# A change to a kernel

A Trainium2 kernel in raw Bass. Each change is traced through the code before it is run; then its result is given, and at the end why.

## The inputs

From the reference program:

~~~python
kernel_name = 'mk_cond_resid_d4_seqx_r4_582bd2'
~~~

The reference program's inputs, by name, type and shape:

~~~text
x: float32 [16, 256, 256]
condB_tauraws: float32 [16]
cond_256: float32 [16, 64]
condB_bn2: float32 [16]
cond_1024: float32 [16, 256]
itok_B_0_2: int32 [16]
fside_Bx8_0: float32 [16, 8]
condB_sharedgateprob: float32 [16]
itok_B_0_7: int32 [16]
L0_cond_tau_ctx: float32 []
L0_cond_Wg: float32 [256, 512]
L0_cond_bg: float32 [256]
L0_cond_Wn1: float32 [64, 256]
L0_cond_bn1: float32 [64]
L0_cond_Wsoma: float32 [256, 256]
L0_cond_bsoma: float32 [256]
L0_cond_Wtemp: float32 [256, 256]
L0_cond_btemp: float32 [256]
L0_cond_Wout: float32 [256, 256]
L0_cond_gamma: float32 [256]
L0_cond_beta: float32 [256]
L1_cond_W1: float32 [256, 64]
L1_cond_b1: float32 [64]
L1_cond_v: float32 [64]
L2_cond_Wg: float32 [8, 256, 1024]
L2_cond_Wu: float32 [8, 256, 1024]
L2_cond_Wd: float32 [8, 1024, 256]
L2_cond_Sg: float32 [256, 1024]
L2_cond_Su: float32 [256, 1024]
L2_cond_Sd: float32 [1024, 256]
L3_cond_W1: float32 [256, 1024]
L3_cond_b1: float32 [1024]
L3_cond_W2: float32 [1024, 192]
L3_cond_b2: float32 [192]
L3_cond_We: float32 [8, 1024, 64]
L3_cond_be: float32 [8, 64]
~~~

## The kernel

This version passes the check below. Parts that the changes do not touch are left out, as marked.

~~~python
from contextlib import ExitStack
import concourse.bass as bass
from concourse import mybir
P = 128
B, S, D = 16, 256, 256
T = B * S
DH = D // P
BB = 2
BT = BB * S
NBLK = T // BT
ND = 16
NE, F = 8, 1024
FC = F // P
PART, NSH = 64, 192
A = 64
HEAD = NE + 1
JOIN = [0, 9, 16, 20, 26, 30, 36, 40]
LAST = [j + NE for j in JOIN]
def members(k):
    return [b for b in range(NBLK) if JOIN[b] <= k <= LAST[b]]
HEAD_RUN = [k + 1 for k in LAST]
HEAD_RUN[-2] = HEAD_RUN[-1]
RUNS = []
# ... lines 24 to 27 left out
WSLOTS = 9
WROW = DH * P * 2 + D
NRAW = 3
LAG = 12.0
HROW = DH * P + NSH
FIRST_CUT = 23
BEHIND = 20
PIECES = 47
PRE = 7
NPRE = BB * PRE
PARTS = [(u, k) for u in range(NPRE) for k in range(4)]
EARLY = {29: 0, 32: 1, 37: 2, 43: 3}
DEPTH = 3
NACC = 4
NEG = -1e30
STEPS, CHUNKS = [], []
# ... lines 44 to 47 left out
UPS, CLOSES = [], []
# ... lines 49 to 51 left out
FIRST_USE = {n: min(i for i, st in enumerate(STEPS) if st[3] == n) for n in range(len(CHUNKS))}
LAST_USE = {n: max(i for i, st in enumerate(STEPS) if st[3] == n) for n in range(len(CHUNKS))}
FINAL_EXPERT = [max(i for i, st in enumerate(STEPS) if st[1] == b and st[0] != HEAD) for b in range(NBLK)]
FINAL_HEAD = [max(i for i, st in enumerate(STEPS) if st[1] == b) for b in range(NBLK)]
FIRST_PAIR = [min(i for i, st in enumerate(STEPS) if st[1] == b) for b in range(NBLK)]
def cut_after(n):
    return LAST_USE[n - WSLOTS] if n >= WSLOTS else None
def side_cost(b, j):
    if 7 <= j < 7 + ND:
        return 2.1
    if b == 0 and j in (1, 26, 30, 32, 45):
        return 0.0
    return {0: 1.3, 5: 1.0, 34: 1.7, 36: 1.4, 42: 1.5, 24: 0.0, 25: 0.0, 29: 0.0, 37: 0.0, 43: 0.0}.get(j, 0.7)
def step_budget(i):
    return 2.4 if FIRST_USE[STEPS[i][3]] == i else 3.4
ON_PE = {2, 3, 4, 5, 27, 31, 33, 38, 39, 41, 44, 46} | set(range(7, 7 + ND))
def order():
# ... lines 69 to 79 left out
        for _ in range((1 if j < 12 and s == 0 else 2) if 7 <= j < 7 + ND else 0):
# ... lines 81 to 103 left out
    res = {0: BB}
# ... lines 105 to 109 left out
    def piece():
        b, s, j = rest[made[0]]
        made[0] += 1
        out.append(("side", b, s, j))
        if j == PIECES - 1:
            res[b] = res.get(b, 0) + 1
        return side_cost(b, j)
    def back():
        i = queue.pop(0)
        out.append(("back", i))
        backs.add(i)
# ... lines 121 to 136 left out
    def pace(i):
        need = {b: sum(side_cost(x, j) for x, _, j in rest[made[0]:ready[b] + 1]) for b in range(NBLK)}
        given, most = 0.0, 0.0
        for k in range(i, len(STEPS)):
            if FIRST_PAIR[STEPS[k][1]] == k:
                most = max(most, need[STEPS[k][1]] / max(1.0, given - 18.0))
            given += step_budget(k)
        return min(1.1, most)
# ... lines 145 to 190 left out
                    credit -= piece()
                for n in range(begun, cut):
                    out.append(("cut_lo", n))
    out.append(("late", queue[-1]))
    while queue:
        back()
    return out
SIDE_PE = (["h1", "soma", "mod", "gate"] + [f"mix{d}" for d in range(ND)]
           + ["tgate", "proj", "var", "attn", "score", "xT", "probT", "pooled"])
SIDE_ACT = (["x_hi", "ctx_hi", "h1", "soma", "mod", "gate", "alpha",
             "t_hi", "tgate", "p_hi", "sq", "q_hi", "cen", "std", "attn", "exp", "xT", "probT"])
SIDE_DVE = (["ctx", "x_lo", "ctx_lo", "mod", "mod_hi", "modpair", "gated"]
            + [f"{what}{d}" for d in range(ND) for what in ("mul", "scan")]
            + ["t_lo", "prod", "p_lo", "q_lo", "rstd", "norm", "affine", "x1", "score",
               "max", "top", "xT_lo", "den", "rden", "prob", "probT_lo", "res"])
SIDE_POOL = [f"add{d}" for d in range(1, ND)]
SPLITS = {"x_hi", "ctx_hi", "t_hi", "p_hi", "q_hi", "x_lo", "ctx_lo", "t_lo", "p_lo", "q_lo", "xT_lo", "probT_lo"}
def stages_in(stages, s, b):
    if 1 <= b <= PRE and stages is not SIDE_DVE:
        return [x for x in stages if x not in ("h1", "soma", "mod")]
    if b:
        return stages
    plain = [x for x in stages if x not in SPLITS and not (s and x == "alpha")]
    if s == 0 and "soma" in plain:
        plain.remove("soma")
        plain.insert(plain.index("mix1" if "mix1" in plain else "alpha") + 1, "soma")
    return plain
def at(stages, s, b, name):
    return sum(len(stages_in(stages, s, x)) for x in range(b)) + stages_in(stages, s, b).index(name) + 1
SETUP_DVE = ["memsets", "mean", "alpha1", "alpha", "blmax", "bltop", "small", "row_sum", "blsum", "blend", "bias",
             "lo0", "lo4", "lo8"]
SETUP_POOL = ["row_mean", "centred", "typ", "t0", "t1", "t2", "cnt0", "cnt1", "sg", "ex", "row", "rows",
              "onehot"]
SETUP_ACT = ["tau", "blexp0", "blexp1", "hi0", "hi4", "hi8"]
def residual_stack_kernel(nc, xT, chunks, head_chunks, sidew, vec128, w64, penalties, ident, we_rows,
# ... lines 226 to 228 left out
    ALU, ACT = mybir.AluOpType, mybir.ActivationFunctionType
    AX = mybir.AxisListType.X
    ctx = ExitStack()
    with ctx:
        def sb(name, shape, dt=fp32):
            return ctx.enter_context(nc.sbuf_tensor(name, shape, dt))
        def sem(name):
            return ctx.enter_context(nc.semaphore(name))
        spots = []
        def cut_slot(name, i):
            spots.append(-(-nc.sbuf_base // 32) * 32)
            return sb(f"{name}{i}", [P, WROW], f32r)
# ... lines 241 to 248 left out
        def hidden(name, i):
            hid_spots.append(-(-nc.sbuf_base // 32) * 32)
            return sb(f"{name}{i}", [P, BT], f32r)
# ... lines 252 to 255 left out
        ema = [sb(f"ema{s}", [P, DH, S]) for s in range(BB)]
        gated = [sb(f"gated{s}", [P, DH, S]) for s in range(BB)]
        temporal = [sb(f"temporal{s}", [P, DH, S]) for s in range(BB)]
        trace = [[sb(f"trace{s}_{i}", [P, DH, S]) for i in range(3)] for s in range(BB)]
        soma = [sb(f"soma{s}", [P, DH, S]) for s in range(BB)]
        small = [sb(f"small{s}", [P, S]) for s in range(BB)]
        mod_pair = [sb(f"mod_pair{s}", [P, S], f32r) for s in range(BB)]
        stat = [sb(f"stat{s}", [P, S]) for s in range(BB)]
        one_hi = [sb(f"one_hi{s}", [P, DH, S], f32r) for s in range(BB)]
        one_lo = [sb(f"one_lo{s}", [P, DH, S], f32r) for s in range(BB)]
        two_hi = [sb(f"two_hi{s}", [P, DH, S], f32r) for s in range(BB)]
        two_lo = [sb(f"two_lo{s}", [P, DH, S], f32r) for s in range(BB)]
        free = spots[len(EARLY):WSLOTS] + spots[WSLOTS + len(EARLY):]
        pre_x = [nc.alloc_sbuf_tensor_at(f"pre_x{i}", [P, DH, S], fp32, offset=at_) for i, at_ in enumerate(free)]
        pre_soma = [nc.alloc_sbuf_tensor_at(f"pre_soma{i}", [P, DH * S], fp32, offset=at_)
# ... lines 271 to 273 left out
        soma_rows = nc.dram_tensor("soma_rows", (NPRE, P, DH * S), fp32, kind="Internal").ap()
        mod_rows = nc.dram_tensor("mod_rows", (NPRE, ND, S), fp32, kind="Internal").ap()
        top = [sb(f"top{s}", [P, 2]) for s in range(BB)]
        den = [sb(f"den{s}", [P, 2]) for s in range(BB)]
        NSPLIT = 10 * D + 2 * A
# ... lines 279 to 281 left out
        parts = acc[3][:, 1, S:S + 6 * B].rearrange("p (n b j) -> p n b j", n=3, b=B)
        def weight(at_, halves, width):
            plain = acc[at_ // (4 * D)][:].rearrange("p h t -> p (h t)")[:, at_ % (4 * D):at_ % (4 * D) + halves * width]
            return [t.rearrange("p (k e) -> p k e", k=halves) for t in (
                side_hi[:, at_:at_ + halves * width], side_lo[:, at_:at_ + halves * width], plain)]
# ... lines 287 to 308 left out
        alpha = sb("alpha", [P, ND + 1])
# ... lines 310 to 323 left out
        bank = [ctx.enter_context(nc.psum_tensor(f"bank{i}", [P, 512], fp32)) for i in range(6)]
        ps_gate, ps_up, ps_side = bank[0:2], bank[2:4], bank[4:6]
        ps_both = [p[:].rearrange("p (h t) -> p h t", h=2) for p in ps_side]
        lead_gate, lead_alpha, lead_mix = ps_up[1][:].rearrange("p (h t) -> p h t", h=2), ps_up[0], ps_gate
        ps_out = ctx.enter_context(nc.psum_tensor("ps_out", [P, DH, BT], fp32))
# ... lines 329 to 331 left out
        s_x = [[sem(f"x_in{s}_{i}") for i in range(2)] for s in range(BB)]
        s_we = [sem(f"we_in{i}") for i in range(2 * BB)]
        s_pen = [sem(f"penalty_in{s}") for s in range(BB)]
        s_prex = [sem(f"pre_x_in{i}") for i in range(len(pre_x))]
        s_store = [sem(f"pre_out{i}") for i in range(3)]
        s_back = [sem(f"pre_back{s}") for s in range(BB)]
        s_y = [sem(f"y_out{i}") for i in range(NACC)]
        su_dve, su_act, su_pe, su_pool = (sem(f"setup_{n}") for n in ("dve", "act", "pe", "pool"))
        l_pe, l_act, l_dve, l_pool = ([sem(f"lane{s}_{n}") for s in range(BB)] for n in ("pe", "act", "dve", "pool"))
        pre_pe, pre_act = sem("pre_pe"), sem("pre_act")
        s_wlo, s_whi, s_rhi, s_rlo = sem("w_lo"), sem("w_hi"), sem("res_hi"), sem("res_lo")
        s_gate, s_up, s_act, s_hid = sem("gate"), sem("up"), sem("activated"), sem("hidden")
        s_hhi, s_hlo, s_down, s_acc = sem("hidden_hi"), sem("hidden_lo"), sem("down"), sem("acc")
        s_half, s_acc0 = sem("down_half"), sem("acc_half")
        ORDER = order()
        SPLIT_AT = {}
# ... lines 348 to 350 left out
        HEAD_CUT = {}
# ... lines 352 to 354 left out
        def f(t):
            return t.bitcast(fp32)
        def su(stages, name):
            return stages.index(name) + 1
        def pe_at(s, b, name):
            return at(SIDE_PE, s, b, name)
        def act_at(s, b, name):
            return at(SIDE_ACT, s, b, name)
        def dve_at(s, b, name):
            return at(SIDE_DVE, s, b, name)
        def pool_at(s, b, name):
            return at(SIDE_POOL, s, b, name)
        def x_at(b):
            return 16 * (b // 2 + 1)
# ... lines 369 to 372 left out
        def _(sp):
            def load_x(b, s):
                q = b * BB + s
                sp.dma_start(x_in[s][b % 2][:], x_blk[:, :, q * S:(q + 1) * S]).then_inc(s_x[s][b % 2], 16)
            def fetch(n):
                if n >= len(CHUNKS):
                    return
                e, b, c = CHUNKS[n]
                if n >= NRAW:
                    sp.wait_ge(s_wlo, n - NRAW + 1)
                raw = w_raw[n % NRAW]
                if e == HEAD:
                    sp.dma_start(raw[:, 0:HROW], head_chunks[c]).then_inc(s_raw[n % NRAW], 16)
                else:
                    sp.dma_start(raw[:], chunks[e, c]).then_inc(s_raw[n % NRAW], 16)
            def load_pre(u):
                q = BB + u
                sp.dma_start(pre_x[u % len(pre_x)][:], x_blk[:, :, q * S:(q + 1) * S]).then_inc(s_prex[u % len(pre_x)], 16)
            def pre(u, k):
                if k == 2:
                    sp.wait_ge(pre_act, 3 * u + 2)
                    sp.dma_start(soma_rows[u], pre_soma[u % 3][:]).then_inc(s_store[u % 3], 16)
                elif k == 3:
                    sp.wait_ge(pre_act, 3 * u + 3)
                    sp.dma_start(mod_rows[u], pre_mod[u % 3][0:ND, :]).then_inc(s_store[u % 3], 16)
                    if u + len(pre_x) < NPRE:
                        load_pre(u + len(pre_x))
            def pre_back(b, s):
                u = (b - 1) * BB + s
                sp.wait_ge(l_dve[s], dve_at(s, b, "ctx"))
                sp.wait_ge(s_store[u % 3], 32 * (u // 3 + 1))
                sp.dma_start(soma[s][:].rearrange("p h t -> p (h t)"), soma_rows[u]).then_inc(s_back[s], 16)
                sp.dma_start(stat[s][0:ND, :], mod_rows[u]).then_inc(s_back[s], 16)
            load_x(0, 0)
            for i in (2, 0):
                sp.dma_start(stage[i], sidew[:, 4 * D * i:min(4 * D * (i + 1), NSPLIT)]).then_inc(s_sidew[i], 16)
            load_x(0, 1)
            sp.dma_start(stage[1], sidew[:, 4 * D:8 * D]).then_inc(s_sidew[1], 16)
            sp.dma_start(typ_i[:], types.partition_broadcast(P)).then_inc(s_route, 16)
            sp.dma_start(ge[:], gates.partition_broadcast(P)).then_inc(s_route, 16)
            sp.dma_start(sg[:, 0, :], shared_gate.partition_broadcast(P)).then_inc(s_route, 16)
            sp.dma_start(ex_i[:], experts.partition_broadcast(P)).then_inc(s_route, 16)
            sp.dma_start(be_sb, be_pad[:]).then_inc(s_late, 16)
            sp.dma_start(wa1_t[:].rearrange("p k a -> p (k a)"), sidew[:, NSPLIT:NSPLIT + 2 * P]).then_inc(s_late, 16)
            sp.dma_start(idn[:], ident[:]).then_inc(s_late, 16)
            for u in range(min(NPRE, len(pre_x))):
                load_pre(u)
# ... lines 420 to 446 left out
        def _(pe):
            mm = nc.tensor.matmul
            def plain_sum(out, pairs):
                for i, (w, x) in enumerate(pairs):
                    last = mm(out, w, x, start=i == 0, stop=i == len(pairs) - 1)
                return last
            def exact_sum(out, quads, start=True, stop=True, lone=True):
                for i, (wh, wl, xh, xl) in enumerate(quads):
                    end = stop and i == len(quads) - 1
                    mm(out, wh, xl, start=start and i == 0, stop=False, skip_group_check=not lone)
                    mm(out, wl, xh, start=False, stop=False, skip_group_check=not lone)
                    last = mm(out, wh, xh, start=False, stop=end, skip_group_check=not lone)
                return last
            def project(both, w, b, xs, halves=range(DH)):
                for h in halves:
                    c = slice(h * P, (h + 1) * P)
                    if b == 0:
                        last = plain_sum(both[:, h, :], [(w[2][:, k, c], x[0]) for k, x in enumerate(xs)])
                    else:
                        last = exact_sum(both[:, h, :], [(w[0][:, k, c], w[1][:, k, c], *x) for k, x in enumerate(xs)])
                return last
            def side(b, s, j):
# ... lines 469 to 492 left out
                elif j == 4:
                    if lead:
                        pe.wait_ge(s_sidew[0], 16)
                        pe.wait_ge(l_dve[s], dve_at(s, b, "ctx"))
                        project(lead_gate, wg, b, one + two, [0])
                    if b == 0:
                        pe.wait_ge(s_vec, 32)
                    pe.wait_ge(l_act[s], act_at(s, b, "h1" if lead else "soma"))
                    mm(ps[:, 0:S], wn2, sm[:], start=True, stop=True).then_inc(l_pe[s], 1)
                elif j == 5:
                    if b == 0:
                        pe.wait_ge(s_sidew[0], 16)
                        pe.wait_ge(l_dve[s], dve_at(s, b, "ctx"))
                    else:
                        pe.wait_ge(l_dve[s], dve_at(s, b, "ctx_lo"))
                    if lead:
                        last = project(lead_gate, wg, b, one + two, [1])
                    else:
                        if not ahead:
                            pe.wait_ge(l_act[s], act_at(s, b, "mod"))
                        last = project(both, wg, b, one + two)
                    last.then_inc(l_pe[s], 1)
                elif 7 <= j < 7 + ND:
                    d = j - 7
                    if d == 0:
                        if not lead:
                            pe.wait_ge(l_act[s], act_at(s, b, "alpha" if b else "gate"))
                        pe.wait_ge(l_dve[s], dve_at(s, b, "modpair"))
                        if b == 0:
                            pe.wait_ge(su_dve, su(SETUP_DVE, "small"))
                    elif not lead:
                        pe.wait_ge(l_dve[s], dve_at(s, b, f"scan{d - 1}" if b else f"mul{d - 1}"))
                    elif d > 1:
                        pe.wait_ge(l_dve[s], dve_at(s, b, f"mul{d - 2}"))
                    mm((lead_mix[d % 2] if lead else ps)[:, 0:S], sel[:, d:d + 1].broadcast_to([P, P]), mod_pair[s][:],
                       start=True, stop=True).then_inc(l_pe[s], 1)
                elif j == 27:
                    pe.wait_ge(l_dve[s], dve_at(s, b, f"scan{ND - 1}" if b == 0 else "t_lo"))
                    if b == 0:
                        pe.wait_ge(l_pool[s], pool_at(s, b, f"add{ND - 1}"))
                        pe.wait_ge(l_act[s], act_at(s, b, "soma"))
                    project(both, wtemp, b, tk).then_inc(l_pe[s], 1)
                elif j == 31:
                    pe.wait_ge(l_dve[s], dve_at(s, b, "prod" if b == 0 else "p_lo"))
                    pe.wait_ge(l_act[s], act_at(s, b, "tgate"))
                    if b == 0:
                        pe.wait_ge(su_pool, su(SETUP_POOL, "centred"))
                    project(both, wout, b, pk).then_inc(l_pe[s], 1)
                elif j == 33:
                    if b == 0:
                        pe.wait_ge(l_act[s], act_at(s, b, "sq" if lead else "cen"))
                        last = plain_sum((lead_mix[0] if lead else ps)[:, 0:S],
                                         [(f(mean_w[:]), gated[s][:, h, :]) for h in range(DH)])
# ... lines 546 to 606 left out
            def front(i):
                e, b, c, n = STEPS[i]
                k, slot = n % WSLOTS, b % 2
                if i == 0:
                    pe.wait_ge(pre_act, 3 * NPRE)
                if i == FIRST_USE[n]:
                    pe.wait_ge(s_wlo, n + 1)
                if c == 0:
                    pe.wait_ge(s_rlo, SPLIT_AT[b, "head" if e == HEAD else "experts"])
                if i > 1:
                    if STEPS[i - 2][0] == HEAD:
                        pe.wait_ge(s_act, i - 1)
                    else:
                        pe.wait_ge(s_hid, UPS[i - 2])
                def quads(at_):
                    cols = [slice(at_ + h * P, at_ + (h + 1) * P) for h in range(DH)]
                    return [(w_hi[k][:, cols[h]], w_lo[k][:, cols[h]], res_hi[slot][:, h, :], res_lo[slot][:, h, :])
                            for h in range(DH)]
                exact_sum(ps_gate[i % 2][:], quads(0)).then_inc(s_gate, 1)
                if e != HEAD:
                    exact_sum(ps_up[i % 2][:], quads(DH * P)).then_inc(s_up, 1)
            def back(i):
                e, b, c, n = STEPS[i]
                wh, wl = w_hi[n % WSLOTS], w_lo[n % WSLOTS]
                hi, lo = hid_hi[i % DEPTH], hid_lo[i % DEPTH]
                pe.wait_ge(s_hlo, i + 1)
                if c == 0 and CLOSES[i]:
                    pe.wait_ge(s_acc0, CLOSES[i])
                ends = {"start": c == 0, "stop": c == FC - 1}
                for h in range(DH):
                    if h and c == 0 and CLOSES[i]:
                        pe.wait_ge(s_acc, CLOSES[i])
                    if e != HEAD:
                        col = slice(2 * DH * P + h * P, 2 * DH * P + (h + 1) * P)
                        last = exact_sum(ps_out[:, h, :], [(wh[:, col], wl[:, col], hi[:], lo[:])], **ends)
                    elif h == 0:
                        col = slice(DH * P, (DH + 1) * P)
                        last = exact_sum(ps_out[:, 0, :], [(wh[:, col], wl[:, col], hi[:], lo[:])], **ends)
                    else:
                        for s in range(BB):
                            col, tok = slice((DH + 1 + s) * P, (DH + 2 + s) * P), slice(s * S, (s + 1) * S)
                            last = exact_sum(ps_out[:, 1, tok], [(wh[:, col], wl[:, col], hi[:, tok], lo[:, tok])],
                                             start=c == 0 and s == 0, stop=c == FC - 1, lone=False)
                    if h == 0 and c == FC - 1:
                        last.then_inc(s_half, 1)
                last.then_inc(s_down, 1)
# ... lines 653 to 667 left out
        def _(act):
# ... lines 669 to 688 left out
            def side(b, s, j):
                ps, both = ps_side[s], ps_both[s]
                X = x_in[s][b % 2]
# ... lines 692 to 711 left out
                elif j == 4:
                    if b == 0:
                        act.wait_ge(su_dve, su(SETUP_DVE, "small"))
                    act.wait_ge(l_pe[s], pe_at(s, b, "mod"))
                    activate(stat[s][0:ND, :], ps[0:ND, 0:S], ACT.Tanh, bias=bn2_half[:], scale=0.5).then_inc(l_act[s], 1)
                elif j == 5:
                    act.wait_ge(l_pe[s], pe_at(s, b, "gate"))
                    for h in range(DH):
                        last = activate(gated[s][:, h, :], (lead_gate if lead else both)[:, h, :], ACT.Tanh,
                                        bias=half128[:, h:h + 1], scale=0.5)
                    last.then_inc(l_act[s], 1)
                    if b == 0:
                        if s:
                            return
                        act.wait_ge(su_dve, su(SETUP_DVE, "alpha"))
                    act.wait_ge(l_act[s], act_at(s, b, "gate"))
                    activate(lead_alpha[:, 0:ND] if lead else ps[:, S:S + ND], alpha[:, 0:ND], ACT.Copy).then_inc(l_act[s], 1)
                elif j == 25 and b:
                    act.wait_ge(l_pool[s], pool_at(s, b, f"add{ND - 1}"))
                    activate(one_hi[s][:], temporal[s][:], ACT.Copy).then_inc(l_act[s], 1)
                elif j == 27:
                    act.wait_ge(l_pe[s], pe_at(s, b, "tgate"))
                    if b == 0:
                        act.wait_ge(l_pool[s], pool_at(s, b, f"add{ND - 1}"))
                    for h in range(DH):
# ... lines 737 to 739 left out
                elif j == 29 and b:
                    act.wait_ge(l_dve[s], dve_at(s, b, "prod"))
                    activate(two_hi[s][:], trace[s][0][:], ACT.Copy).then_inc(l_act[s], 1)
                elif j == 31:
                    act.wait_ge(l_pe[s], pe_at(s, b, "proj"))
                    activate(gated[s][:], both, ACT.Square, scale=0.5).then_inc(l_act[s], 1)
                    if b:
                        act.wait_ge(l_act[s], act_at(s, b, "sq"))
                        activate(one_hi[s][:], gated[s][:], ACT.Copy).then_inc(l_act[s], 1)
                    activate(ema[s][:], both, ACT.Copy, scale=0.5).then_inc(l_act[s], 1)
                    if lead:
                        activate(junk[:, 0:1], eps[:], ACT.Sqrt)
                elif j == 33:
                    act.wait_ge(l_pe[s], pe_at(s, b, "var"))
                    activate(stat[s][:], (lead_mix[0] if lead else ps)[:, 0:S], ACT.Sqrt, bias=eps[:]).then_inc(l_act[s], 1)
                    if lead:
                        activate(junk[:, 1:2], eps[:], ACT.Tanh)
                elif j == 38:
                    act.wait_ge(l_pe[s], pe_at(s, b, "attn"))
                    activate(small[s][0:A, :], ps[0:A, 0:S], ACT.Tanh, bias=ba1[0:A]).then_inc(l_act[s], 1)
                elif j == 41:
                    act.wait_ge(l_dve[s], dve_at(s, b, "top"))
                    score, prob = trace[s][0:2]
                    for jh in range(2):
# ... lines 764 to 766 left out
                    if lead:
                        activate(junk[:, 2:3], eps[:], ACT.Silu)
                    act.wait_ge(l_pe[s], pe_at(s, b, "xT"))
                    activate((gated if b == 0 else one_hi)[s][:], both, ACT.Copy).then_inc(l_act[s], 1)
                elif j == 44:
                    act.wait_ge(l_pe[s], pe_at(s, b, "probT"))
                    activate((soma if b == 0 else two_hi)[s][:], both, ACT.Copy).then_inc(l_act[s], 1)
            def cut(n):
                e, b, c = CHUNKS[n]
                k, raw = n % WSLOTS, w_raw[n % NRAW]
                act.wait_ge(s_raw[n % NRAW], 16 * (n // NRAW + 1))
                if cut_after(n) is not None:
                    act.wait_ge(s_down, cut_after(n) + 1)
                if e != HEAD:
                    last = activate(w_hi[k][:], raw[:], ACT.Copy)
                else:
                    we = [we_in[b % 2 * BB + s] for s in range(BB)]
                    if c == 0:
                        for s in range(BB):
                            act.wait_ge(s_we[b % 2 * BB + s], 16 * (b // 2 + 1))
                    activate(w_hi[k][:, 0:HROW], raw[:, 0:HROW], ACT.Copy)
                    activate(w_hi[k][:, HROW:HROW + PART], we[0][:, c * PART:(c + 1) * PART], ACT.Copy)
                    activate(w_hi[k][:, HROW + PART:HROW + 2 * PART], raw[:, HROW - PART:HROW], ACT.Copy)
                    last = activate(w_hi[k][:, HROW + 2 * PART:HROW + 3 * PART], we[1][:, c * PART:(c + 1) * PART], ACT.Copy)
                last.then_inc(s_whi, 1)
            def split(slot, b, kind):
                if kind == "head":
                    act.wait_ge(s_acc, CLOSES[FINAL_EXPERT[b]])
                else:
                    for s in range(BB):
                        act.wait_ge(l_dve[s], dve_at(s, b, "res"))
                    if b >= 2:
                        act.wait_ge(s_gate, FINAL_HEAD[b - 2] + 1)
                activate(res_hi[slot][:], acc[b % NACC][:], ACT.Copy).then_inc(s_rhi, 1)
            def front(i):
                e, b, c, n = STEPS[i]
                h = hid[i % 3]
                act.wait_ge(s_gate, i + 1)
                if i >= 3:
                    act.wait_ge(s_hlo, i - 2)
                if e == HEAD:
                    activate(h[:], ps_gate[i % 2][:], ACT.Gelu, bias=b1h[:, c:c + 1]).then_inc(s_act, 1)
                else:
                    activate(h[:], ps_gate[i % 2][:], ACT.Silu).then_inc(s_act, 1)
            def pre(u, k):
                if k == 0:
                    act.wait_ge(pre_pe, 3 * u + 1)
                    activate(pre_small[u % 2][0:A, :], ps_out[0:A, 1, 0:S], ACT.Gelu, bias=bn1[0:A]).then_inc(pre_act, 1)
                elif k == 2:
                    act.wait_ge(pre_pe, 3 * u + 2)
# ... lines 817 to 822 left out
                elif k == 3:
                    act.wait_ge(pre_pe, 3 * u + 3)
                    activate(pre_mod[u % 3][0:ND, :], lead_gate[0:ND, 0, :], ACT.Tanh, bias=bn2_half[:], scale=0.5).then_inc(pre_act, 1)
            def late(i):
                if i == 0:
                    for k in range(3):
                        act.wait_ge(s_store[k], 32 * len(range(k, NPRE, 3)))
                if STEPS[i][0] == HEAD:
                    act.wait_ge(s_act, i + 1)
                else:
                    act.wait_ge(s_hid, UPS[i])
                if i >= DEPTH:
                    act.wait_ge(s_down, i - DEPTH + 1)
                activate(hid_hi[i % DEPTH][:], hid[i % 3][:], ACT.Copy).then_inc(s_hhi, 1)
            act.dma_start(tau[:], taus.partition_broadcast(P)).then_inc(s_tau, 16)
            act.dma_start(bl[:], blendT[:]).then_inc(s_bl, 16)
            act.dma_start(c64[:], w64[:]).then_inc(s_vec, 16)
            act.dma_start(v128[:], vec128[:]).then_inc(s_vec, 16)
            act.wait_ge(s_tau, 16)
            activate(alpha[:], tau[:], ACT.Exp).then_inc(su_act, 1)
            for x in ORDER:
                if x[0] == "side":
# ... lines 845 to 851 left out
                elif x[0] == "split":
                    split(*x[1:])
                elif x[0] == "front":
                    front(x[1])
                elif x[0] == "late":
                    late(x[1])
        @block.vector
        def _(dve):
            V, TS, TT, STT = nc.vector, nc.vector.tensor_scalar, nc.vector.tensor_tensor, nc.vector.scalar_tensor_tensor
            def done(name):
                dve.wait_ge(su_dve, su(SETUP_DVE, name))
            def setup(j):
                if j == "part2":
                    dve.wait_ge(su_act, su(SETUP_ACT, "hi8"))
                    TT(side_lo[:, 8 * D:NSPLIT], stage[2], f(side_hi[:, 8 * D:NSPLIT]), ALU.subtract).then_inc(su_dve, 1)
                elif j == "blend":
                    dve.wait_ge(s_bl, 16)
                    V.tensor_reduce(bl_top[:], bl[:], AX, ALU.max).then_inc(su_dve, 1)
                    done("blmax")
                    TS(bl_top[:], bl_top[:], -1.0, None, ALU.mult).then_inc(su_dve, 1)
                elif j == "weights":
                    dve.wait_ge(s_vec, 32)
                    TS(half128[:, 0:2], bg, 0.5, None, ALU.mult)
                    TS(half128[:, 2:4], btemp, 0.5, None, ALU.mult)
                    TS(bn2_half[:], bn2, 0.5, None, ALU.mult)
                    V.tensor_copy(sel[:], sel_src).then_inc(su_dve, 1)
                    dve.wait_ge(s_sidew[2], 16)
                    V.tensor_reduce(row_sum[:], stage[2][:, 0:2 * D].rearrange("p (k e) -> p k e", k=2), AX,
# ... lines 880 to 895 left out
            def side(b, s, j):
# ... lines 897 to 901 left out
                def mine(name):
                    dve.wait_ge(l_dve[s], dve_at(s, b, name))
                if j == 0:
                    dve.wait_ge(s_x[s][b % 2], x_at(b))
# ... lines 906 to 911 left out
                elif j == 1 and b:
                    dve.wait_ge(l_act[s], act_at(s, b, "x_hi"))
                    TT(one_lo[s][:], X[:], f(one_hi[s][:]), ALU.subtract).then_inc(l_dve[s], 1)
                elif j == 2 and b:
                    dve.wait_ge(l_act[s], act_at(s, b, "ctx_hi"))
                    TT(two_lo[s][:], cen[:], f(two_hi[s][:]), ALU.subtract).then_inc(l_dve[s], 1)
                elif j == 5:
                    if 1 <= b <= PRE:
                        dve.wait_ge(s_back[s], 32 * b)
                    else:
                        dve.wait_ge(l_act[s], act_at(s, b, "mod"))
                    TS(mod, mod, 0.5, 1.0, ALU.mult, ALU.add).then_inc(l_dve[s], 1)
                    mine("mod")
                    V.tensor_copy(mod_pair[s][0:ND, :], mod).then_inc(l_dve[s], 1)
                    mine("mod_hi")
                    TT(mod_pair[s][32:32 + ND, :], mod, f(mod_pair[s][0:ND, :]), ALU.subtract).then_inc(l_dve[s], 1)
                elif j == 6:
                    dve.wait_ge(l_act[s], act_at(s, b, "gate"))
                    STT(gated[s][:], gated[s][:], 1.0, X[:], ALU.add, ALU.mult).then_inc(l_dve[s], 1)
                elif 7 <= j < 7 + ND:
                    d = j - 7
                    tr = trace[s][d % 3]
                    if d == 0:
                        mine("gated")
                    if d == 0 and b == 0:
                        done("blend")
                    if d > 3:
                        dve.wait_ge(l_pool[s], pool_at(s, b, f"add{d - 3}"))
                    dve.wait_ge(l_pe[s], pe_at(s, b, f"mix{d}"))
                    for h in range(DH):
                        last = STT(tr[:, h, :], gated[s][:, h, :], bl[:, h, d:d + 1],
                                   (lead_mix[d % 2] if lead else ps)[:, 0:S], ALU.mult, ALU.mult)
                    last.then_inc(l_dve[s], 1)
                    mine(f"mul{d}")
                    if d == 0:
                        dve.wait_ge(l_act[s if b else 0], act_at(s if b else 0, b, "alpha"))
                    decay = ps[:, S + d:S + d + 1] if b else lead_alpha[:, d:d + 1]
                    for h in range(DH):
                        last = V.tensor_tensor_scan((temporal[s] if d == 0 else tr)[:, h, :], decay.broadcast_to([P, S]),
                                                    tr[:, h, :], 0.0, ALU.mult, ALU.add)
                    last.then_inc(l_dve[s], 1)
                elif j == 26 and b:
                    dve.wait_ge(l_act[s], act_at(s, b, "t_hi"))
                    TT(one_lo[s][:], temporal[s][:], f(one_hi[s][:]), ALU.subtract).then_inc(l_dve[s], 1)
                elif j == 28:
                    dve.wait_ge(l_act[s], act_at(s, b, "tgate"))
                    STT(trace[s][0][:], trace[s][0][:], 1.0, soma[s][:], ALU.add, ALU.mult).then_inc(l_dve[s], 1)
                elif j == 30 and b:
                    dve.wait_ge(l_act[s], act_at(s, b, "p_hi"))
                    TT(two_lo[s][:], trace[s][0][:], f(two_hi[s][:]), ALU.subtract).then_inc(l_dve[s], 1)
                elif j == 32 and b:
                    dve.wait_ge(l_act[s], act_at(s, b, "q_hi"))
                    TT(one_lo[s][:], gated[s][:], f(one_hi[s][:]), ALU.subtract).then_inc(l_dve[s], 1)
                elif j == 34:
                    dve.wait_ge(l_act[s], act_at(s, b, "std"))
                    V.reciprocal(stat[s][:], stat[s][:]).then_inc(l_dve[s], 1)
                elif j == 35:
                    mine("rstd")
                    TT(cen[:], cen[:], stat[s][:].unsqueeze(1).broadcast_to([P, DH, S]), ALU.mult).then_inc(l_dve[s], 1)
                elif j == 36:
                    mine("norm")
# ... lines 973 to 975 left out
                    mine("affine")
                    TT(x1[:], cen[:], X[:], ALU.add).then_inc(l_dve[s], 1)
                elif j == 39:
                    dve.wait_ge(s_pen[s], 16 * (b + 1))
# ... lines 980 to 1011 left out
            def cut(n):
                e, b, c = CHUNKS[n]
                k, raw = n % WSLOTS, w_raw[n % NRAW]
                dve.wait_ge(s_whi, n + 1)
                def lo(cols, src):
                    return TT(w_lo[k][:, cols], src, f(w_hi[k][:, cols]), ALU.subtract)
                if e != HEAD:
                    last = lo(slice(0, WROW), raw[:])
                else:
                    we = [we_in[b % 2 * BB + s] for s in range(BB)]
                    lo(slice(0, HROW), raw[:, 0:HROW])
                    lo(slice(HROW, HROW + PART), we[0][:, c * PART:(c + 1) * PART])
                    lo(slice(HROW + PART, HROW + 2 * PART), raw[:, HROW - PART:HROW])
                    last = lo(slice(HROW + 2 * PART, HROW + 3 * PART), we[1][:, c * PART:(c + 1) * PART])
                last.then_inc(s_wlo, 1)
            def split(slot, b, kind):
                dve.wait_ge(s_rhi, split_no[0] + 1)
                split_no[0] += 1
                TT(res_lo[slot][:], acc[b % NACC][:], f(res_hi[slot][:]), ALU.subtract).then_inc(s_rlo, 1)
            split_no = [0]
            def front(i):
                if STEPS[i][0] != HEAD:
                    dve.wait_ge(s_act, i + 1)
                    dve.wait_ge(s_up, UPS[i])
                    h = hid[i % 3]
                    TT(h[:], h[:], ps_up[i % 2][:], ALU.mult).then_inc(s_hid, 1)
            def back(i):
                e, b, c, n = STEPS[i]
                if c < FC - 1:
                    return
                X = acc[b % NACC]
                if last_close.get(b):
                    dve.wait_ge(s_acc, last_close[b])
                last_close[b] = CLOSES[i]
                for h in range(DH):
                    if h == 0:
                        dve.wait_ge(s_half, CLOSES[i])
                    else:
                        dve.wait_ge(s_down, i + 1)
                    if e == HEAD and h == 0:
                        last = STT(X[:, 0, :], ps_out[:, 0, :], b2a, X[:, 0, :], ALU.add, ALU.add)
                    else:
                        for s in range(BB):
                            q, tok = b * BB + s, slice(s * S, (s + 1) * S)
                            if e == HEAD:
                                last = STT(X[:, 1, tok], ps_out[:, 1, tok], bias_b[:, q:q + 1], X[:, 1, tok], ALU.add, ALU.add)
                            else:
                                last = STT(X[:, h, tok], ps_out[:, h, tok], coef[:, e, q:q + 1],
                                           X[:, h, tok], ALU.mult, ALU.add)
                    if h == 0:
                        last.then_inc(s_acc0, 1)
                last.then_inc(s_acc, 1)
# ... lines 1064 to 1089 left out
        def _(pool):
            G, TT, TS, STT = (nc.gpsimd, nc.gpsimd.tensor_tensor, nc.gpsimd.tensor_scalar,
                              nc.gpsimd.scalar_tensor_tensor)
            def done(name):
                pool.wait_ge(su_pool, su(SETUP_POOL, name))
# ... lines 1095 to 1136 left out
            def gather(b, lanes):
                if b < 2:
                    done("rows")
                else:
                    pool.wait_ge(s_wlo, HEAD_CUT[b - 2] + 1)
                for s in lanes:
                    i, q = b % 2 * BB + s, b * BB + s
                    nc.gpsimd.indirect_dma_start(
                        out=we_in[i][:], out_offset=None, in_=we_rows[:],
                        in_offset=bass.IndirectOffsetOnAxis(ap=ex_row[:, q:q + 1], axis=0)).then_inc(s_we[i], 16)
# ... lines 1147 to 1162 left out
            def late(i):
                pool.wait_ge(s_hhi, i + 1)
                nc.gpsimd.tensor_tensor(hid_lo[i % DEPTH][:], hid[i % 3][:], f(hid_hi[i % DEPTH][:]),
                                        ALU.subtract).then_inc(s_hlo, 1)
# ... lines 1167 to 1180 left out
def kernel(**inputs):
# ... lines 1182 to 1185 left out
    def rows(w):
        k = w.shape[0] // P
        return np.ascontiguousarray(w.reshape(k, P, -1).transpose(1, 0, 2)).reshape(P, -1)
    def cols(v):
        return v.reshape(-1, P).T
    def wide(w):
        return np.concatenate([w, np.zeros((w.shape[0], P - w.shape[1]), w.dtype)], 1)
    def tall(w):
        return np.concatenate([w, np.zeros((P - w.shape[0], w.shape[1]), w.dtype)], 0)
    def chunk_rows(gate, up, down):
        first = [w.reshape(DH, P, FC, P).transpose(2, 1, 0, 3).reshape(FC, P, DH * P) for w in (gate, up)]
        return np.concatenate(first + [down.reshape(FC, P, D)], axis=2)
# ... lines 1198 to 1240 left out
    for name, arr in arrays.items():
        arr = np.ascontiguousarray(arr)
        maps[f"in_{name}"] = arr
        args.append(nc.dram_tensor(f"in_{name}", arr.shape, mybir.dt.from_np(arr.dtype), kind="ExternalInput").ap())
    args.append(nc.dram_tensor("out_yT", (D, T), mybir.dt.float32, kind="ExternalOutput").ap())
# ... lines 1246 to 1249 left out
~~~

## The check

Each version is built for the chip and then run in the instruction-level simulator with its race detector on. The run must end, and the outputs must be finite and agree with the reference within bounds. A version can fail by a data race, a semaphore race, a deadlock, NaN or inf, wrong values, a read of memory that it has not written, or a refusal by the build. The simulator fills memory that was never written with NaN and refuses most reads of bytes that still belong to an earlier tile. The race detector takes semaphore waits and drains, with what follows from them, as order. Queue order serves between TensorE's matmuls and transposes, except in the row-tile case below; on another engine it does not order a compute instruction's write after an earlier compute instruction's read, whatever the distance. It also counts as data races, when nothing orders them, two engines on one PSUM bank and 32-partition quadrant, reads included; two matmuls from different row tiles of one tiling mode into one bank and quadrant; and two Pool instructions in which different Q7 cores both read or both write the same 16 partitions, the cores being counted from each operand's start partition. A wait on an engine's compute instruction covers its earlier compute instructions. Most reads of SBUF or PSUM bytes last written under another tensor's name are refused, padding included.

## Change 1, to the kernel above

~~~diff
--- before.py
+++ after.py
@@ -194,11 +194,24 @@
     out.append(("late", queue[-1]))
     while queue:
         back()
-    return out
+    placed, front, piece_of = [], 0, {}
+    for x in out:
+        if x[0] == "front":
+            front = len(placed)
+        elif x[0] == "side":
+            _, b, s, j = x
+            if b and 7 <= j < 7 + ND:
+                k = max(front, piece_of[s] + 1)
+                placed.insert(k, ("mix", b, s, j - 7))
+                piece_of = {lane: p + (p >= k) for lane, p in piece_of.items()}
+                front += front > k
+            piece_of[s] = len(placed)
+        placed.append(x)
+    return placed
 SIDE_PE = (["h1", "soma", "mod", "gate"] + [f"mix{d}" for d in range(ND)]
            + ["tgate", "proj", "var", "attn", "score", "xT", "probT", "pooled"])
-SIDE_ACT = (["x_hi", "ctx_hi", "h1", "soma", "mod", "gate", "alpha",
-             "t_hi", "tgate", "p_hi", "sq", "q_hi", "cen", "std", "attn", "exp", "xT", "probT"])
+SIDE_ACT = (["x_hi", "ctx_hi", "h1", "soma", "mod", "gate", "alpha"] + [f"mix{d}" for d in range(ND)]
+            + ["t_hi", "tgate", "p_hi", "sq", "q_hi", "cen", "std", "attn", "exp", "xT", "probT"])
 SIDE_DVE = (["ctx", "x_lo", "ctx_lo", "mod", "mod_hi", "modpair", "gated"]
             + [f"{what}{d}" for d in range(ND) for what in ("mul", "scan")]
             + ["t_lo", "prod", "p_lo", "q_lo", "rstd", "norm", "affine", "x1", "score",
@@ -206,11 +219,13 @@
 SIDE_POOL = [f"add{d}" for d in range(1, ND)]
 SPLITS = {"x_hi", "ctx_hi", "t_hi", "p_hi", "q_hi", "x_lo", "ctx_lo", "t_lo", "p_lo", "q_lo", "xT_lo", "probT_lo"}
 def stages_in(stages, s, b):
-    if 1 <= b <= PRE and stages is not SIDE_DVE:
+    if b and stages is SIDE_ACT:
         return [x for x in stages if x not in ("h1", "soma", "mod")]
     if b:
-        return stages
+        return [x for x in stages if x not in ("h1", "soma", "mod", "mod_hi", "modpair") and not x.startswith("mix")]
     plain = [x for x in stages if x not in SPLITS and not (s and x == "alpha")]
+    if stages is SIDE_ACT:
+        plain = [x for x in plain if not x.startswith("mix")]
     if s == 0 and "soma" in plain:
         plain.remove("soma")
         plain.insert(plain.index("mix1" if "mix1" in plain else "alpha") + 1, "soma")
@@ -259,8 +274,14 @@
         trace = [[sb(f"trace{s}_{i}", [P, DH, S]) for i in range(3)] for s in range(BB)]
         soma = [sb(f"soma{s}", [P, DH, S]) for s in range(BB)]
         small = [sb(f"small{s}", [P, S]) for s in range(BB)]
-        mod_pair = [sb(f"mod_pair{s}", [P, S], f32r) for s in range(BB)]
         stat = [sb(f"stat{s}", [P, S]) for s in range(BB)]
+        pair_spots = []
+        def row_slot(s, i):
+            if i == 0:
+                pair_spots.append(-(-nc.sbuf_base // 32) * 32)
+            return sb(f"mod_on{s}_{i}", [P, S])
+        mod_on = [[row_slot(s, i) for i in range(2)] + [stat[s]] for s in range(BB)]
+        mod_pair = [nc.alloc_sbuf_tensor_at(f"mod_pair{s}", [P, S], f32r, offset=at_) for s, at_ in enumerate(pair_spots)]
         one_hi = [sb(f"one_hi{s}", [P, DH, S], f32r) for s in range(BB)]
         one_lo = [sb(f"one_lo{s}", [P, DH, S], f32r) for s in range(BB)]
         two_hi = [sb(f"two_hi{s}", [P, DH, S], f32r) for s in range(BB)]
@@ -335,6 +356,7 @@
         s_prex = [sem(f"pre_x_in{i}") for i in range(len(pre_x))]
         s_store = [sem(f"pre_out{i}") for i in range(3)]
         s_back = [sem(f"pre_back{s}") for s in range(BB)]
+        s_on = [[sem(f"mod_on{s}_{i}_in") for i in range(3)] for s in range(BB)]
         s_y = [sem(f"y_out{i}") for i in range(NACC)]
         su_dve, su_act, su_pe, su_pool = (sem(f"setup_{n}") for n in ("dve", "act", "pe", "pool"))
         l_pe, l_act, l_dve, l_pool = ([sem(f"lane{s}_{n}") for s in range(BB)] for n in ("pe", "act", "dve", "pool"))
@@ -402,7 +424,6 @@
                 sp.wait_ge(l_dve[s], dve_at(s, b, "ctx"))
                 sp.wait_ge(s_store[u % 3], 32 * (u // 3 + 1))
                 sp.dma_start(soma[s][:].rearrange("p h t -> p (h t)"), soma_rows[u]).then_inc(s_back[s], 16)
-                sp.dma_start(stat[s][0:ND, :], mod_rows[u]).then_inc(s_back[s], 16)
             load_x(0, 0)
             for i in (2, 0):
                 sp.dma_start(stage[i], sidew[:, 4 * D * i:min(4 * D * (i + 1), NSPLIT)]).then_inc(s_sidew[i], 16)
@@ -512,16 +533,15 @@
                             pe.wait_ge(l_act[s], act_at(s, b, "mod"))
                         last = project(both, wg, b, one + two)
                     last.then_inc(l_pe[s], 1)
-                elif 7 <= j < 7 + ND:
+                elif b == 0 and 7 <= j < 7 + ND:
                     d = j - 7
                     if d == 0:
                         if not lead:
-                            pe.wait_ge(l_act[s], act_at(s, b, "alpha" if b else "gate"))
+                            pe.wait_ge(l_act[s], act_at(s, b, "gate"))
                         pe.wait_ge(l_dve[s], dve_at(s, b, "modpair"))
-                        if b == 0:
-                            pe.wait_ge(su_dve, su(SETUP_DVE, "small"))
+                        pe.wait_ge(su_dve, su(SETUP_DVE, "small"))
                     elif not lead:
-                        pe.wait_ge(l_dve[s], dve_at(s, b, f"scan{d - 1}" if b else f"mul{d - 1}"))
+                        pe.wait_ge(l_dve[s], dve_at(s, b, f"mul{d - 1}"))
                     elif d > 1:
                         pe.wait_ge(l_dve[s], dve_at(s, b, f"mul{d - 2}"))
                     mm((lead_mix[d % 2] if lead else ps)[:, 0:S], sel[:, d:d + 1].broadcast_to([P, P]), mod_pair[s][:],
@@ -727,6 +747,10 @@
                     act.wait_ge(l_act[s], act_at(s, b, "gate"))
                     activate(lead_alpha[:, 0:ND] if lead else ps[:, S:S + ND], alpha[:, 0:ND], ACT.Copy).then_inc(l_act[s], 1)
                 elif j == 25 and b:
+                    if b + 1 < NBLK:
+                        act.wait_ge(l_act[s], act_at(s, b, f"mix{ND - 1}"))
+                        spread(s, b + 1, 0)
+                        spread(s, b + 1, 1)
                     act.wait_ge(l_pool[s], pool_at(s, b, f"add{ND - 1}"))
                     activate(one_hi[s][:], temporal[s][:], ACT.Copy).then_inc(l_act[s], 1)
                 elif j == 27:
@@ -771,6 +795,22 @@
                 elif j == 44:
                     act.wait_ge(l_pe[s], pe_at(s, b, "probT"))
                     activate((soma if b == 0 else two_hi)[s][:], both, ACT.Copy).then_inc(l_act[s], 1)
+            def spread(s, b, d):
+                u = (b - 1) * BB + s
+                act.dma_start(mod_on[s][d % 3][:], mod_rows[u:u + 1, d, :].broadcast_to([P, S])).then_inc(s_on[s][d % 3], 16)
+            def mix(b, s, d):
+                k = d % 3
+                if d == 0:
+                    act.wait_ge(l_act[s], act_at(s, b, "alpha"))
+                    act.wait_ge(l_dve[s], dve_at(s, b - 1, "res"))
+                    spread(s, b, 2)
+                else:
+                    act.wait_ge(l_act[s], act_at(s, b, f"mix{d - 1}"))
+                    if d + 2 < ND:
+                        spread(s, b, d + 2)
+                    act.wait_ge(l_dve[s], dve_at(s, b, f"mul{d - 1}"))
+                act.wait_ge(s_on[s][k], 16 * ((ND // 3 + (k < ND % 3)) * (b - 1) + d // 3 + 1))
+                activate(ps_side[s][:, 0:S], mod_on[s][k][:], ACT.Copy, bias=1.0, scale=0.5).then_inc(l_act[s], 1)
             def cut(n):
                 e, b, c = CHUNKS[n]
                 k, raw = n % WSLOTS, w_raw[n % NRAW]
@@ -827,6 +867,9 @@
                 if i == 0:
                     for k in range(3):
                         act.wait_ge(s_store[k], 32 * len(range(k, NPRE, 3)))
+                    for s in range(BB):
+                        spread(s, 1, 0)
+                        spread(s, 1, 1)
                 if STEPS[i][0] == HEAD:
                     act.wait_ge(s_act, i + 1)
                 else:
@@ -855,6 +898,8 @@
                     front(x[1])
                 elif x[0] == "late":
                     late(x[1])
+                elif x[0] == "mix":
+                    mix(*x[1:])
         @block.vector
         def _(dve):
             V, TS, TT, STT = nc.vector, nc.vector.tensor_scalar, nc.vector.tensor_tensor, nc.vector.scalar_tensor_tensor
@@ -915,11 +960,8 @@
                 elif j == 2 and b:
                     dve.wait_ge(l_act[s], act_at(s, b, "ctx_hi"))
                     TT(two_lo[s][:], cen[:], f(two_hi[s][:]), ALU.subtract).then_inc(l_dve[s], 1)
-                elif j == 5:
-                    if 1 <= b <= PRE:
-                        dve.wait_ge(s_back[s], 32 * b)
-                    else:
-                        dve.wait_ge(l_act[s], act_at(s, b, "mod"))
+                elif j == 5 and b == 0:
+                    dve.wait_ge(l_act[s], act_at(s, b, "mod"))
                     TS(mod, mod, 0.5, 1.0, ALU.mult, ALU.add).then_inc(l_dve[s], 1)
                     mine("mod")
                     V.tensor_copy(mod_pair[s][0:ND, :], mod).then_inc(l_dve[s], 1)
@@ -937,14 +979,17 @@
                         done("blend")
                     if d > 3:
                         dve.wait_ge(l_pool[s], pool_at(s, b, f"add{d - 3}"))
-                    dve.wait_ge(l_pe[s], pe_at(s, b, f"mix{d}"))
+                    if b:
+                        dve.wait_ge(l_act[s], act_at(s, b, f"mix{d}"))
+                    else:
+                        dve.wait_ge(l_pe[s], pe_at(s, b, f"mix{d}"))
                     for h in range(DH):
                         last = STT(tr[:, h, :], gated[s][:, h, :], bl[:, h, d:d + 1],
                                    (lead_mix[d % 2] if lead else ps)[:, 0:S], ALU.mult, ALU.mult)
                     last.then_inc(l_dve[s], 1)
                     mine(f"mul{d}")
-                    if d == 0:
-                        dve.wait_ge(l_act[s if b else 0], act_at(s if b else 0, b, "alpha"))
+                    if d == 0 and b == 0:
+                        dve.wait_ge(l_act[0], act_at(0, b, "alpha"))
                     decay = ps[:, S + d:S + d + 1] if b else lead_alpha[:, d:d + 1]
                     for h in range(DH):
                         last = V.tensor_tensor_scan((temporal[s] if d == 0 else tr)[:, h, :], decay.broadcast_to([P, S]),
@@ -955,6 +1000,8 @@
                     TT(one_lo[s][:], temporal[s][:], f(one_hi[s][:]), ALU.subtract).then_inc(l_dve[s], 1)
                 elif j == 28:
                     dve.wait_ge(l_act[s], act_at(s, b, "tgate"))
+                    if b:
+                        dve.wait_ge(s_back[s], 16 * b)
                     STT(trace[s][0][:], trace[s][0][:], 1.0, soma[s][:], ALU.add, ALU.mult).then_inc(l_dve[s], 1)
                 elif j == 30 and b:
                     dve.wait_ge(l_act[s], act_at(s, b, "p_hi"))
~~~

### Trace

1. The diff in order.
- `order()`: inserts ("mix", b, s, d) entries for b ≥ 1 ahead of pieces j = 7..22.
- Stage lists: SIDE_ACT gains mix0..15 for b ≥ 1; PE loses its mixes; DVE loses mod, mod_hi and modpair.
- Buffers: `mod_on[s]` has two new [P, S] slots plus `stat[s]`; `mod_pair[s]` is aliased onto slot 0.
- Semaphores: `s_on[s][0..2]` added. SP no longer loads `stat` rows.
- PE: mix matmuls for b = 0 only.
- ACT: `spread` (DMA), `mix` (Copy into `ps_side[s][:, 0:S]`), spreads at j == 25 and in `late(0)`.
- DVE: j == 5 for b = 0 only; mul waits on ACT's mix; j == 28 waits `s_back[s]` at 16·b.

2. Placement. NBLK = 4096 / 512 = 8, so b runs 1..7. A mix goes to `k = max(front, piece_of[s] + 1)`, so always after the previous piece of its own lane. With k == front, `front += front > k` leaves front on the mix just inserted. Could a later insertion then break lane order? The same lane's `piece_of[s]` was reset to `len(placed)` and lies beyond it; the other lane has no dependence on that mix. Mix d needs only mul{d-1} from piece j = 6+d, already placed. No cycle shows here.

3. Stage counts. ACT for b ≥ 1 emits x_hi, ctx_hi, gate, alpha, mix0..mix15, t_hi. Alpha comes at j = 5, t_hi at j = 25, and the mixes in between, matching SIDE_ACT. DVE's list for b ≥ 1 drops exactly the three stages no longer issued, and its `mul` names do not start with "mix". PE drops h1, soma, mod and mix for b ≥ 1. Whether PE and ACT skip j = 3 and 4 for b ≥ 1 lies in partly left-out lines; since PRE = 7, that condition had to hold for b = 1..7 already.

4. `s_on` counts. Sixteen rows over three slots: slot 0 takes d = 0,3,..,15, six rows; slots 1 and 2 take five. `ND // 3 + (k < ND % 3)` gives 6, 5, 5. For b = 1, d = 0 the wait is 16; b = 1, d = 15 gives 16·6 = 96; b = 2, d = 0 gives 16·7 = 112; b = 7, d = 15 gives 16·(36+6) = 672. Can two DMAs be in flight on one semaphore? Mix d issues row d+2 into slot (d-1) % 3 after waiting for `mix{d-1}`, whose own wait consumed that slot's previous DMA. At j == 25, slots 0 and 1 are refilled after the wait on mix15. One in flight per semaphore, closed.

5. DRAM rows. `late(0)` waits `s_store[k]` at 32 times the number of u with u % 3 == k, so every soma and mod store has landed before ACT issues the first spread. Row u = (b-1)·2 + s reaches 13, below NPRE = 14. The source is [1, S] broadcast to [P, S]; the destination is SBUF on an HWDGE queue. The Copy computes 0.5·x + 1.0, what `TS(mod, mod, 0.5, 1.0, ...)` made for these blocks before, with immediate operands.

6. Aliasing. `mod_pair` is read by PE in b = 0. Slot 0 is rewritten in `late(0)`, after s_act or s_hid for step 0. Front 0 requires split 0, which waits "res" of both lanes in b = 0, beyond all mix matmuls. The DMA writes all 128 partitions under `mod_on` before ACT reads that name. No stale name remains. Growth is one KiB per lane for slot 1; the total cannot be formed.

7. `stat[s]` as slot 2. Row 2 of block b is loaded after res of b-1. ACT's Sqrt at j == 33 writes `stat` after mix14 read it. For b = 7 the j == 25 wait on mix15 is absent, but t_hi waits pool add15, which follows DVE's scan15, itself behind `act_at(s, b, "mix15")`. Ordered. `s_back` now gets 16 per block, matching the wait 16·b at j == 28.

8. The PSUM bank under the mix. For b ≥ 1, alpha is put by ACT at `ps[:, S:S + ND]`, in the same 2 KiB bank as the mix's `ps_side[s][:, 0:S]`: S = 256, so columns 0..255 and 256..271 of one 512-column bank. Question: what keeps ACT's write of mix d away from DVE's use of that bank?
- DVE, trip d-1: STT reads `ps[:, 0:S]` and increments mul{d-1}. It then waits `mine(f"mul{d-1}")` and runs `V.tensor_tensor_scan` with `decay = ps[:, S + d - 1:S + d]` broadcast, reading the same bank on all four quadrants. It then increments scan{d-1}.
- ACT, mix d: waits `l_act` at mix{d-1}, then `l_dve[s]` at mul{d-1}, then `s_on`, and writes `ps_side[s][:, 0:S]`.

9. Hand run for b = 1, s = 0, d = 1. DVE posts mul0. ACT's last lane wait is now met, and so is DVE's `mine("mul0")`. If row 1 has landed (spread in `late(0)`), ACT writes columns 0..255 while scan0 reads column 256 of bank 4. Does another wait order them? `s_on[s][1]` depends on a DMA issued long before. For d = 8, row 8 was issued in mix6. ACT's `l_dve` wait only knows mul{d-1}; none of these reaches scan{d-1}. In the reverse direction, scan{d-1} precedes the wait for mix d on DVE, so ACT's write is not ordered before it either.

10. The removed code carried this order: PE waited for `f"scan{d - 1}" if b else f"mul{d - 1}"`. The mul form was used for b = 0, where `decay` comes from `lead_alpha`, which is `ps_up[0]`, another bank. The new mix copied the mul form into blocks whose alpha shares the bank. The Trainium skill's PSUM page states that two engines in one bank and quadrant collide even at disjoint columns, and that software must guard by bank and quadrant. ACT's write against DVE's read is such a pair.

11. Remaining places. DVE's mul d waits mix d, so the tensor read itself is ordered. PE's tgate waits t_lo, after all mixes. The alpha write precedes mix0 by `act_at(s, b, "alpha")`, which also covers ACT's gate reads. No earlier failure shows in these.

12. Weighing. Counts, aliasing, DRAM order and placement close. The wait that stops at mul{d-1} recurs for d = 1..15 in every block from 1 on, both lanes, and the missing order between scan{d-1} and mix d first arises in block 1. The forecast is a PSUM bank conflict between ScalarE and VectorE, reported as a data race.

Verdict before the run: it fails with a data race (chance of passing: 5 in 100).

### Result

The version failed with a data race.

~~~text
PsumBankConflict: PSUM bank conflict (core 0): Activation WRITE(bank4) and the earlier DVE READ(bank4) both use PSUM bank 4, partitions 0-31, and nothing orders them: the earlier instruction is DVE instruction #212 and engine Activation is only synchronized with DVE instructions through #210.
Prior Instruction I-23635 : DVE TensorScalarPtr out=[dt.float32@temporal0_set+256:[[512, 128], [1, 256]]] in=[dt.float32@bank4_set+256:[[512, 128], [0, 256]], 0, dt.float32@trace0_0_set+256:[[512, 128], [1, 256]]] op0=AluOpType.mult reverse0=False op1=AluOpType.add reverse1=False apply_transpose=False is_tensor_scalar_addr=False is_scalar_tensor_tensor=True is_tensor_tensor_scan=True negate_second_output=False  update:S[lane0_dve]++1
Current Instruction I-16266 : ACT Activation wait:S[mod_on0_1_in]>=16 out=[dt.float32@bank4_set:[[512, 128], [1, 256]]] in=[dt.float32@mod_on0_1_set:[[256, 128], [1, 256]], 1, 0.5, 0] func=ActivationFunctionType.Copy  update:S[lane0_act]++1
~~~

## Trying a fix

Steps 8 to 10 found this fault. The Activation write to bank4, after `mod_on0_1_in` >= 16, is mix1; DVE #212 is scan0's second half, reading bank4+256; #210 is mul0's end. A repair can make each mix wait for scan{d-1}.

~~~diff
--- before.py
+++ after.py
@@ -809,5 +809,5 @@
                     if d + 2 < ND:
                         spread(s, b, d + 2)
-                    act.wait_ge(l_dve[s], dve_at(s, b, f"mul{d - 1}"))
+                    act.wait_ge(l_dve[s], dve_at(s, b, f"scan{d - 1}"))
                 act.wait_ge(s_on[s][k], 16 * ((ND // 3 + (k < ND % 3)) * (b - 1) + d // 3 + 1))
                 activate(ps_side[s][:, 0:S], mod_on[s][k][:], ACT.Copy, bias=1.0, scale=0.5).then_inc(l_act[s], 1)
~~~

Scan{d-1} is the later post of the same DVE piece, so its wait also covers mul{d-1} and orders both bank reads before the mix. The scan needs nothing from mix d, and mix entries follow that piece in the order, so no cycle arises. No count or space changes. What remains is a second fault in left-out lines or in the aliased `mod_pair`, or a stall between the lanes; both look less likely than a pass. Chance of passing: 84 in 100.

The patched version passed the check.

The run confirms that the wait on `scan{d - 1}` closes the conflict and leaves no second fault for this check; the patched version was not run on a chip. It cures the fault. It gives up the overlap of mix d with scan{d-1}, which the kernel before the change did not have either. The try's "each mix" is too wide: mix0 has no earlier scan in its block and takes the other branch. No other printed place needs the change.

## Why change 1 failed

The deciding rule is on the Trainium skill's PSUM page: two engines may not use one bank and quadrant at once, even at disjoint columns. Before the change PE made the mix, and for b ≥ 1 its wait on `scan{d - 1}` kept that write behind the decay read.

A chip would be harmed too when the accesses overlap: that page measured error 1004 and mostly wrong data for the colliding reader, here the scan's decay, while a write that collided only with a read landed intact.

The trace in hindsight. The forecast was right. Steps 8 to 10 decided it.

Step 6 is false in "after s_act or s_hid for step 0". The spreads in `late(0)` stand before those waits. What orders them is `act.wait_ge(s_gate, i + 1)` in ACT's earlier `front(0)`, since PE's front 0 follows the mix matmuls and waits `s_rlo`. The closure of the aliasing doubt still holds.

Step 3 on the j = 3 and 4 conditions, and step 7 on pool's add15, rested on left-out lines. The patched version keeps the placement, counts, aliasing and spreads and passes, which settles those doubts for the check.

To carry over. When a PSUM write moves to another engine, list every read and write of that bank and quadrant by other engines, disjoint columns included, and check that waits put each of them before or after the moved write. A wait form taken from a case whose operand lies in another bank may be too early and has to be checked again.
